# A change to a kernel

A Trainium2 kernel in Tile. Each change is traced through the code before it is run; then its result is given, and at the end why.

## The inputs

From the reference program:

~~~python
kernel_name = 'mk_cond_resid_d4_seqx_r4_21c2b9'
~~~

The reference program's inputs, by name, type and shape:

~~~text
x: float32 [8, 256, 512]
cond_2048: float32 [8, 512]
L0_cond_Wq: float32 [256, 256]
L0_cond_Wo: float32 [256, 256]
L1_cond_W_emb: float32 [512, 1024]
L1_cond_b_emb: float32 [1024]
L1_cond_g_norm: float32 [512]
L1_cond_W_qkv: float32 [512, 1536]
L1_cond_g_q: float32 [32]
L1_cond_g_k: float32 [32]
L1_cond_W_out: float32 [512, 512]
L2_cond_coupling: float32 [512, 512]
L2_cond_bias: float32 [512]
L3_cond_W_ih: float32 [512, 1536]
L3_cond_W_hh: float32 [512, 1536]
L3_cond_b_ih: float32 [1536]
L3_cond_b_hh: float32 [1536]
~~~

## The kernel

This version passes the check below.

~~~python
import math
from contextlib import ExitStack
import concourse.bass as bass
from concourse import mybir
from concourse.masks import make_identity
from concourse._compat import with_exitstack
F32 = mybir.dt.float32
AF = mybir.ActivationFunctionType
ALU = mybir.AluOpType
AX = mybir.AxisListType
PSUM = bass.MemoryType.PSUM
P = 128
B, T, D = 8, 256, 512
NJ = D // P
def attention(ctx, tc, cst, x, cond, wqT, woT, w_emb, b_emb, g_norm, w_qkv, g_q, g_k, w_out, follow):
    nc = tc.nc
    ident = cst["ident"]
    condT = cst["condT"]
    NEG = 1e30
    EPS = 1e-6
    DH = 32
    SC = 1.0 / math.sqrt(DH)
    U = 8
    wp = ctx.enter_context(tc.tile_pool(name="a_w", bufs=1))
    big = ctx.enter_context(tc.tile_pool(name="a_big", bufs=1))
    two = ctx.enter_context(tc.tile_pool(name="a_two", bufs=2))
    sm = ctx.enter_context(tc.tile_pool(name="a_sm", bufs=6))
    first = ExitStack()
    fone = first.enter_context(tc.tile_pool(name="a_fone", bufs=1, side="right"))
    ftwo = first.enter_context(tc.tile_pool(name="a_ftwo", bufs=2, side="right"))
    ps_s = ctx.enter_context(tc.tile_pool(name="a_ps_s", bufs=5, space=PSUM))
    ps_c = ctx.enter_context(tc.tile_pool(name="a_ps_c", bufs=1, space=PSUM))
    def bank(shape, name):
        return ps_s.tile(shape, F32, tag="s", name=name)
    def other_bank(shape, tag, name):
        return ps_c.tile(shape, F32, tag=tag, name=name)
    def line(name):
        return sm.tile([P, D], F32, tag="line", name=name, bufs=6)
    dram = ctx.enter_context(tc.tile_pool(name="a_dram", bufs=1, space=bass.MemoryType.DRAM))
    x2d = {}
    xs, mks = {}, {}
    def load(b):
        xs[b] = two.tile([P, 2, D], F32, tag="x", name=f"x_{b}", bufs=5)
        nc.sync.dma_start(xs[b], x[b].rearrange("(k p) t -> p k t", p=P))
        mks[b] = fone.tile([P, D], F32, tag="mk", name=f"mk_{b}", bufs=2)
        nc.sync.dma_start(mks[b], cond[b].partition_broadcast(P))
    wq_sb = fone.tile([P, 2, 256], F32, name="wq_sb")
    with tc.manual_schedule():
        nc.sync.dma_start(wq_sb, wqT.rearrange("(k p) e -> p k e", p=P))
        load(0)
        cst["rest"]()
        vec = wp.tile([12, P], F32, name="vec")
        nc.sync.dma_start(vec[0:8, :], b_emb.rearrange("(f p) -> f p", p=P))
        nc.sync.dma_start(vec[8:12, :], g_norm.rearrange("(f p) -> f p", p=P))
        gq_sb = wp.tile([P, 1], F32, name="gq_sb")
        gk_sb = wp.tile([P, 1], F32, name="gk_sb")
        for i in range(4):
            nc.sync.dma_start(gq_sb[32 * i : 32 * i + 32, :], g_q.unsqueeze(1))
            nc.sync.dma_start(gk_sb[32 * i : 32 * i + 32, :], g_k.unsqueeze(1))
        wemb = [
            two.tile([P, 2 * D], F32, tag=tag, name=f"wemb_{k}", bufs=bufs)
            for k, (tag, bufs) in enumerate((("qT", 1), ("kT", 1), ("vt", 2), ("vt", 2)))
        ]
        for k in range(NJ):
            nc.sync.dma_start(wemb[k], w_emb[k * P : (k + 1) * P, :])
        load(1)
        wo_sb = fone.tile([P, 2, 256], F32, name="wo_sb")
        nc.sync.dma_start(wo_sb, woT.rearrange("(k p) e -> p k e", p=P))
    wqkv_sb = wp.tile([P, NJ, 3 * D], F32, name="wqkv_sb")
    wout_sb = wp.tile([P, NJ, D], F32, name="wout_sb")
    def load_weights():
        nc.sync.dma_start(wqkv_sb, w_qkv.rearrange("(k p) f -> p k f", p=P))
        nc.sync.dma_start(wout_sb, w_out.rearrange("(k p) f -> p k f", p=P))
    gqs = wp.tile([P, 1], F32, name="gqs")
    mhalf = wp.tile([P, 16], F32, name="mhalf")
    nc.vector.memset(mhalf, -0.5)
    ones = wp.tile([P, P], F32, name="ones")
    nc.vector.memset(ones, 1.0)
    negT = wp.tile([P, NJ, B], F32, name="negT")
    nc.vector.tensor_scalar(negT, condT, NEG, -NEG, ALU.mult, ALU.add)
    mxp0 = [fone.tile([P, NJ, P], F32, name=f"mxp0_{i}") for i in range(2)]
    mxp1 = wp.tile([P, 2, P], F32, name="mxp1")
    for t in (*mxp0, mxp1):
        nc.vector.memset(t, 0.0)
    G = wp.tile([P, NJ, B], F32, name="G")
    shift = wp.tile([P, NJ, B], F32, name="shift")
    vecT = wp.tile([P, 12], F32, name="vecT")
    ssT = wp.tile([P, 8, B], F32, name="ssT")
    def modulation(f):
        if f == 0:
            nc.vector.tensor_scalar_mul(gqs, gq_sb, SC)
            pv = bank([P, 28], "pvs")
            nc.tensor.transpose(pv, cst["vecs"], ident[0:28, 0:28])
            nc.vector.tensor_copy(cst["vecS"], pv)
            pv = bank([P, 12], "pv")
            nc.tensor.transpose(pv, vec, ident[0:12, 0:12])
            nc.vector.tensor_copy(vecT, pv)
        pe = bank([P, 2, B], f"pe_{f}")
        for i in range(2):
            for k in range(NJ):
                nc.tensor.matmul(
                    pe[:, i, :],
                    lhsT=wemb[k][:, (f + i) * P : (f + i + 1) * P],
                    rhs=condT[:, k, :],
                    start=(k == 0),
                    stop=(k == NJ - 1),
                )
        add = vecT[:, f : f + 2].unsqueeze(2).to_broadcast([P, 2, B])
        nc.vector.tensor_tensor(ssT[:, f : f + 2, :], pe, add, ALU.add)
        if f == 6:
            nc.vector.tensor_scalar_add(G, ssT[:, 0:NJ, :], 1.0)
            nc.vector.tensor_tensor(G, G, vecT[:, 8:12].unsqueeze(2).to_broadcast([P, NJ, B]), ALU.mult)
            nc.vector.tensor_copy(shift, ssT[:, NJ:8, :])
    def add_identity():
        for c in range(NJ):
            nc.vector.tensor_add(wout_sb[:, c, c * P : (c + 1) * P], wout_sb[:, c, c * P : (c + 1) * P], ident)
    def values(pc, half, v, exs):
        for k in range(2 * len(exs)):
            for h in range(4):
                nc.tensor.matmul(
                    pc[32 * h : 32 * h + 32, half, :],
                    lhsT=v(k, h) if half == 0 else ones[:, 0:DH],
                    rhs=exs[k // 2][h][:, k % 2, :],
                    start=(k == 0),
                    stop=(k == 2 * len(exs) - 1),
                )
    def weigh(pc, out, n):
        r = sm.tile([P, 256], F32, tag="r", name=f"r_{n}", bufs=2)
        nc.vector.reciprocal(r, pc[:, 1, :])
        nc.vector.tensor_mul(out, pc[:, 0, :], r)
    qms, qtoks, means, scs, bcs, pc0s, ctxTs = {}, {}, {}, {}, {}, {}, {}
    def project(b, e):
        if e == 0:
            qms[b] = ftwo.tile([P, 2, D], F32, tag="qm", name=f"qm_{b}")
            qtoks[b] = ftwo.tile([P, NJ, 256], F32, tag="qtok", name=f"qtok_{b}")
        ps = bank([P, D], f"psq_{b}_{e}")
        for k in range(2):
            nc.tensor.matmul(
                ps, lhsT=wq_sb[:, k, e * P : (e + 1) * P], rhs=xs[b][:, k, :], start=(k == 0), stop=(k == 1)
            )
        nc.vector.tensor_mul(qms[b][:, e, :], ps, mks[b])
        qt = line(f"qt_{b}_{e}")
        means[b, e] = sm.tile([P, 1], F32, tag="mean", name=f"mean_{b}_{e}")
        nc.scalar.activation(qt, ps, AF.Identity, accum_out=means[b, e])
        nc.gpsimd.tensor_scalar_mul(means[b, e], means[b, e], -1.0 / D)
        return qt
    def project_out(b, e, qt):
        pt = bank([P, NJ, P], f"ptq_{b}_{e}")
        for c in range(NJ):
            nc.tensor.transpose(pt[:, c, :], qt[:, c * P : (c + 1) * P], ident)
        nc.scalar.copy(qtoks[b][:, :, e * P : (e + 1) * P], pt)
    def scores0(b, e, kc):
        qm = qms[b]
        ss = [bank([P, D], f"s0_{b}_{e}_{kc}_{h}") for h in range(4)]
        for h in range(4):
            r = 32 * h
            nc.tensor.matmul(
                ss[h], lhsT=qm[r : r + 32, e, kc * P : (kc + 1) * P], rhs=qm[r : r + 32, e, :], start=True, stop=True
            )
        sc = ftwo.tile([P, 4, D], F32, tag="sc", name=f"sc_{b}_{e}_{kc}", bufs=7)
        for h in range(4):
            nc.scalar.copy(sc[:, h, :], ss[h])
        scs[b, e, kc] = sc
    def maxima0(b, e, qc):
        nc.vector.tensor_reduce(
            mxp0[e].rearrange("p q (h i) -> p q h i", i=32)[:, qc, :, 0], scs[b, e, qc], AX.X, ALU.max
        )
    def rows0(b, e):
        pt = bank([P, NJ, P], f"pm0_{b}_{e}")
        for qc in range(NJ):
            nc.tensor.transpose(pt[:, qc, :], mxp0[e][:, qc, :], ident)
        mrow = ftwo.tile([P, D], F32, tag="mrow", name=f"mrow0_{b}_{e}", bufs=1)
        nc.scalar.copy(mrow, pt.rearrange("p q n -> p (q n)"))
        bc = bcs[b, e] = ftwo.tile([P, 4, D], F32, tag="bc", name=f"bc_{b}_{e}", bufs=1)
        row = dram.tile([4, D], F32, tag="row", name=f"row_{b}_{e}", bufs=2)
        nc.sync.dma_start(row, mrow.rearrange("(h i) n -> h i n", i=32)[:, 0, :])
        nc.sync.dma_start(bc, row.rearrange("h n -> (h n)").partition_broadcast(P).rearrange("p (h n) -> p h n", h=4))
    def weights0(b, e, kc):
        sc = scs[b, e, kc]
        nc.vector.tensor_sub(sc, sc, bcs[b, e])
    def exps0(b, e, kc):
        sc = scs[b, e, kc]
        nc.scalar.activation(sc, sc, AF.Exp, bias=negT[:, kc, b : b + 1], scale=SC)
    def values0(b, e, kc):
        if kc == 0:
            if e == 0:
                ctxTs[b] = fone.tile([P, 2, D], F32, tag="ctxT", name=f"ctxT_{b}")
            pc0s[b, e] = [other_bank([P, D], f"c{i}", f"pc0_{b}_{e}_{i}") for i in range(2)]
        sc = scs.pop((b, e, kc))
        for half in range(2):
            for h in range(4):
                o = e * P + h * DH
                nc.tensor.matmul(
                    pc0s[b, e][half][32 * h : 32 * h + 32, :],
                    lhsT=qtoks[b][:, kc, o : o + DH] if half == 0 else ones[:, 0:DH],
                    rhs=sc[:, h, :],
                    start=(kc == 0),
                    stop=(kc == NJ - 1),
                )
    def weigh0(b, e):
        fill = ftwo.tile([P, D], F32, tag="fill", name=f"fill_{b}_{e}", bufs=1)
        nc.gpsimd.tensor_scalar(fill, mks[b], -1.0, means[b, e], ALU.add, ALU.mult)
        cx = ctxTs[b][:, e, :]
        pv, pn = pc0s[b, e]
        for i in range(2):
            t = slice(256 * i, 256 * i + 256)
            r = sm.tile([P, 256], F32, tag="r", name=f"r_0_{b}_{e}_{i}", bufs=2)
            nc.vector.reciprocal(r, pn[:, t])
            nc.vector.scalar_tensor_tensor(cx[:, t], r, 1e30, pv[:, t], ALU.min, ALU.mult)
        nc.gpsimd.tensor_tensor(cx, cx, mks[b], ALU.mult)
        nc.gpsimd.tensor_tensor(cx, cx, fill, ALU.add)
    def masked_out(b):
        for m in range(2):
            ps = bank([P, D], f"pso_{b}_{m}")
            for k in range(2):
                nc.tensor.matmul(
                    ps, lhsT=wo_sb[:, k, m * P : (m + 1) * P], rhs=ctxTs[b][:, k, :], start=(k == 0), stop=(k == 1)
                )
            nc.vector.tensor_add(xs[b][:, m, :], ps, xs[b][:, m, :])
    xhs, xnTs, qTs, kTs, vts, mrows1, exs1, oTs = {}, {}, {}, {}, {}, {}, {}, {}
    def normalize(b):
        ss = sm.tile([P, 2], F32, tag="ss", name=f"ss_{b}")
        xh = [line(f"xh_{b}_{m}") for m in range(2)]
        for m in range(2):
            nc.scalar.activation(xh[m], xs[b][:, m, :], AF.Square, accum_out=ss[:, m : m + 1])
        rr = sm.tile([P, 2], F32, tag="rr", name=f"rr_{b}")
        nc.gpsimd.tensor_scalar(rr, ss, 1.0 / D, EPS, ALU.mult, ALU.add)
        nc.gpsimd.tensor_tensor(rr, rr, mhalf[:, 0:2], ALU.pow)
        for m in range(2):
            nc.scalar.activation(xh[m], xs[b][:, m, :], AF.Copy, scale=rr[:, m : m + 1])
        xhs[b] = xh
    def modulate(b):
        xnT = xnTs[b] = big.tile([P, NJ, 256], F32, tag="xnT", name=f"xnT_{b}")
        xh = xhs[b]
        for c2 in range(2):
            pt = bank([P, 2, 256], f"ptx_{b}_{c2}")
            for i in range(2):
                c = 2 * c2 + i
                for m in range(2):
                    nc.tensor.transpose(pt[:, i, m * P : (m + 1) * P], xh[m][:, c * P : (c + 1) * P], ident)
            for i in range(2):
                c = 2 * c2 + i
                nc.scalar.activation(
                    xnT[:, c, :], pt[:, i, :], AF.Identity, bias=shift[:, c, b : b + 1], scale=G[:, c, b : b + 1]
                )
    def qkv(b, part, m):
        n = f"{b}_{m}_{part}"
        ps = bank([P, D], f"psqkv_{n}")
        for c in range(NJ):
            nc.tensor.matmul(
                ps,
                lhsT=xnTs[b][:, c, m * P : (m + 1) * P],
                rhs=wqkv_sb[:, c, part * D : (part + 1) * D],
                start=(c == 0),
                stop=(c == NJ - 1),
            )
        if part == 2:
            if m == 0:
                vts[b] = two.tile([P, 2, D], F32, tag="vt", name=f"vt_{b}", bufs=2)
            nc.scalar.copy(vts[b][:, m, :], ps)
            return None
        sq = line(f"sq_{n}")
        nc.scalar.activation(sq, ps, AF.Square)
        qr = line(f"qr_{n}")
        nc.scalar.copy(qr, ps)
        return sq, qr
    def qkv_norm(b, part, m, sq, qr):
        n = f"{b}_{m}_{part}"
        s16 = sm.tile([P, 16], F32, tag="s16", name=f"s16_{n}")
        nc.vector.tensor_reduce(s16, sq.rearrange("p (h d) -> p h d", d=DH), AX.X, ALU.add)
        r16 = sm.tile([P, 16], F32, tag="r16", name=f"r16_{n}")
        nc.gpsimd.tensor_scalar(r16, s16, 1.0 / DH, EPS, ALU.mult, ALU.add)
        nc.gpsimd.tensor_tensor(r16, r16, mhalf[:, 0:16], ALU.pow)
        nc.gpsimd.tensor_tensor(
            qr.rearrange("p (h d) -> p h d", d=DH),
            qr.rearrange("p (h d) -> p h d", d=DH),
            r16.unsqueeze(2).to_broadcast([P, 16, DH]),
            ALU.mult,
        )
    def qkv_out(b, part, m, qr):
        pt = bank([P, NJ, P], f"ptqk_{b}_{m}_{part}")
        for c in range(NJ):
            nc.tensor.transpose(pt[:, c, :], qr[:, c * P : (c + 1) * P], ident)
        ts, tag, g = ((qTs, "qT", gqs), (kTs, "kT", gk_sb))[part]
        if m == 0:
            ts[b] = two.tile([P, NJ, 256], F32, tag=tag, name=f"{tag}_{b}", bufs=1)
        nc.scalar.activation(ts[b][:, :, m * P : (m + 1) * P], pt, AF.Copy, scale=g)
    def maxima1(b, c):
        qT, kT = qTs[b], kTs[b]
        ss = []
        for h in range(4):
            n = f"n1_{b}_{c}_{h}"
            ss.append(other_bank([P, 2, 256], f"c{h}", n) if b == B - 1 and h < 2 else bank([P, 2, 256], n))
        for qc in range(2):
            for h in range(4):
                r = 32 * h
                nc.tensor.matmul(
                    ss[h][:, qc, :],
                    lhsT=qT[r : r + 32, c, qc * P : (qc + 1) * P],
                    rhs=kT[r : r + 32, c, :],
                    start=True,
                    stop=True,
                )
        for h in range(4):
            nc.vector.tensor_reduce(mxp1[:, :, 32 * h], ss[h], AX.X, ALU.max)
    def rows1(b, c):
        pt = bank([P, 2, P], f"pm1_{b}_{c}")
        for qc in range(2):
            nc.tensor.transpose(pt[:, qc, :], mxp1[:, qc, :], ident)
        mrows1[b, c] = two.tile([P, 256], F32, tag="mrow1", name=f"mrow1_{b}_{c}")
        nc.scalar.activation(mrows1[b, c], pt.rearrange("p q n -> p (q n)"), AF.Copy, scale=-1.0)
    def weights1(b, c):
        qT, kT, mrow = qTs[b], kTs[b], mrows1[b, c]
        ss = [bank([P, 2, 256], f"s1_{b}_{c}_{h}") for h in range(4)]
        for i in range(2):
            for h in range(4):
                r = 32 * h
                nc.tensor.matmul(
                    ss[h][:, i, :],
                    lhsT=kT[r : r + 32, c, i * P : (i + 1) * P],
                    rhs=qT[r : r + 32, c, :],
                    start=True,
                    stop=False,
                )
            for h in range(4):
                r = 32 * h
                nc.tensor.matmul(
                    ss[h][:, i, :], lhsT=ones[r : r + 1, :], rhs=mrow[r : r + 1, :], start=False, stop=True
                )
        exs1[b, c] = []
        for h in range(4):
            ex = sm.tile([P, 2, 256], F32, tag="ex1", name=f"ex1_{b}_{c}_{h}", bufs=4)
            nc.scalar.activation(ex, ss[h], AF.Exp)
            exs1[b, c].append(ex)
    def values1(b, c):
        if c == 0:
            oTs[b] = big.tile([P, NJ, 256], F32, tag="oT", name=f"oT_{b}")
        pc = other_bank([P, 2, 256], "c2", f"pc1_{b}_{c}")
        for half in range(2):
            values(pc, half, lambda k, h: vts[b][:, k, c * P + h * DH : c * P + (h + 1) * DH], [exs1[b, c]])
        weigh(pc, oTs[b][:, c, :], f"1_{b}_{c}")
    def modulated_out(b, m):
        n = f"{b}_{m}"
        ps = bank([P, D], f"psx2_{n}")
        for c in range(NJ):
            nc.tensor.matmul(
                ps, lhsT=oTs[b][:, c, m * P : (m + 1) * P], rhs=wout_sb[:, c, :], start=(c == 0), stop=(c == NJ - 1)
            )
        x2 = line(f"x2_{n}")
        nc.vector.tensor_tensor(
            x2.rearrange("p (m j i) -> p j m i", j=NJ, m=NJ),
            ps.rearrange("p (j m i) -> p j m i", j=NJ, m=NJ),
            xs[b][:, m, :].rearrange("p (j m i) -> p j m i", j=NJ, m=NJ),
            ALU.add,
        )
        return x2
    def modulated_turn(b, m, x2):
        pt = bank([P, NJ, P], f"ptx2_{b}_{m}")
        for j in range(NJ):
            nc.tensor.transpose(pt[:, j, :], x2[:, j * P : (j + 1) * P], ident)
        if "x2T" in cst:
            nc.scalar.copy(cst["x2T"][:, :, b, m * P : (m + 1) * P], pt)
            return
        o = line(f"x2o_{b}_{m}")
        nc.scalar.copy(o, pt.rearrange("p j n -> p (j n)"))
        x2d[b, m] = dram.tile([P, D], F32, name=f"x2d_{b}_{m}")
        nc.sync.dma_start(x2d[b, m], o)
    PARTS = ((2, 0), (2, 1), (1, 0), (1, 1), (0, 0), (0, 1))
    norms, parts, HEADS, OUT = [], {}, [], []
    for b in range(B):
        per = 2 if b >= B - 2 else 1
        norms.append(U * b + U + (2 if b == B - 1 else 3))
        start = norms[b] + (2 if b != B - 2 else 3)
        for i, part in enumerate(PARTS):
            parts.setdefault(start + i // per, []).append((b, *part))
        HEADS.append(start + len(PARTS) // per)
        OUT.append((HEADS[b] + 6, HEADS[b] + (8 if per == 1 else 7)))
    def at(g, rel, n=1):
        b, r = divmod(g - rel, U)
        return (b, r) if 0 <= b < B and r < n else None
    def heads(g, rel, which=range(B)):
        for b in which:
            if 0 <= g - HEADS[b] - rel < NJ:
                return b, g - HEADS[b] - rel
        return None
    left, due = {}, {}
    def leave(kind):
        for key in [k for k in left if k[0] == kind]:
            yield *key[1:], left.pop(key)
    with tc.manual_schedule():
        for g in range(-5, OUT[-1][1] + 2):
            a0, v0 = at(g, -4, U), at(g, 2, U)
            w1, v1 = heads(g, 1), heads(g, 2)
            a1, early = heads(g, 1, range(B - 2)), heads(g, 0, range(B - 2, B))
            late = a1 is not None or heads(g, 0, range(B - 2)) is not None
            turns = list(leave("qkv"))
            if a1:
                maxima1(*a1)
                if v1:
                    values1(*v1)
                if a := due.pop("weigh", None):
                    weigh0(*a)
            elif a0:
                scores0(a0[0], a0[1] // 4, a0[1] % 4)
            if (a := at(g, -3, U)) and a[1] % 4 == 3 and g > 0 and not a1:
                rows0(a[0], a[1] // 4)
            if v0 and not late:
                values0(v0[0], v0[1] // 4, v0[1] % 4)
            for a in leave("qt"):
                project_out(*a)
            if g == OUT[-1][1] + 1:
                cst["soon"]()
            for a in leave("x2"):
                modulated_turn(*a)
            if g - 1 in norms:
                modulate(norms.index(g - 1))
            if a1 and a0:
                scores0(a0[0], a0[1] // 4, a0[1] % 4)
            if (a := at(g, -3, U)) and a[1] % 4 == 3 and a1:
                rows0(a[0], a[1] // 4)
            if w1:
                rows1(*w1)
            if e0 := at(g, 1, U):
                weights0(e0[0], e0[1] // 4, e0[1] % 4)
                if not late:
                    exps0(e0[0], e0[1] // 4, e0[1] % 4)
            if v0 and not late and v0[1] % 4 == 3:
                weigh0(v0[0], v0[1] // 4)
            if a0 and a0[1] % 4 < 3:
                maxima0(a0[0], a0[1] // 4, a0[1] % 4)
            if a := at(g, -5, 2):
                left["qt", a[0], a[1]] = project(*a)
            if a := at(g, U + 2):
                masked_out(a[0])
            if 3 <= g < 7:
                modulation(2 * g - 6)
            if g == U:
                add_identity()
            if g in norms:
                normalize(norms.index(g))
            made = [(part, qkv(*part)) for part in parts.get(g, ())]
            for b in range(B):
                if g in OUT[b]:
                    m = OUT[b].index(g)
                    left["x2", b, m] = modulated_out(b, m)
            if a0 and a0[1] % 4 == 3:
                maxima0(a0[0], a0[1] // 4, 3)
            if g == -1:
                rows0(0, 0)
            for part, lines in made:
                if lines:
                    qkv_norm(*part, *lines)
                    left["qkv", *part] = lines[1]
            if not w1:
                for a in turns:
                    qkv_out(*a)
            if early:
                maxima1(*early)
            if v1 and not a1:
                values1(*v1)
            if w1:
                weights1(*w1)
                for a in turns:
                    qkv_out(*a)
            if e0 and late:
                exps0(e0[0], e0[1] // 4, e0[1] % 4)
            if v0 and late:
                values0(v0[0], v0[1] // 4, v0[1] % 4)
                if v0[1] % 4 == 3:
                    due["weigh"] = v0[0], v0[1] // 4
            if (a2 := at(g, -7)) and a2[0] > 1:
                load(a2[0])
            if g == -1:
                load_weights()
            if g == U * B + 2:
                first.close()
                follow()
                for (b, m), d in x2d.items():
                    nc.sync.dma_start(
                        cst["x2T"][:, :, b, m * P : (m + 1) * P], d.rearrange("p (j n) -> p j n", j=NJ)
                    )
def scan_weights(pool, nc, cT, w_ih, w_hh):
    tiles = []
    for name, w in (("cT", cT), ("wih", w_ih), ("whh", w_hh)):
        t = pool.tile([P, NJ, w.shape[1]], F32, name=f"{name}_sb")
        for j in range(NJ):
            nc.sync.dma_start(t[32 * j : 32 * j + 32], w.rearrange("(j m i) n -> j i m n", j=NJ, m=NJ)[j])
        tiles.append(t if w.shape[1] == D else t.rearrange("p m (g n) -> p m g n", n=D))
    return tiles
def scans(ctx, tc, cst, bias, b_ih, b_hh, x2T, out):
    nc = tc.nc
    condS = cst["condS"]
    DT, EPSL, ALPHA, BETA, CLAMP = 0.01, 0.08, 0.7, 0.8, 20.0
    A1, A2, A6 = 0.5 * DT, DT, DT / 6.0
    OFF = ALPHA / BETA
    aE = A1 * EPSL
    LM = aE * BETA
    IC = (A1, A1, A2, A6)
    LIN = (1.0 + A1, A1, A2, 1.0 / 3.0 + A6)
    CUB = tuple(c / 3.0 for c in IC)
    WP = (
        -A1,
        -A1 + A1 * LM,
        -A2 + A2 * LM * (1.0 - LM),
        -A6 + A6 * 2.0 * LM * (1.0 - LM + LM * LM),
    )
    EQ = (
        (),
        (1.0 - A1 * aE,),
        (1.0 + A2 * LM * aE, -A2 * aE),
        (
            -1.0 / 3.0 - A6 * 2.0 * LM * LM * aE,
            1.0 / 3.0 + A6 * 2.0 * LM * aE,
            2.0 / 3.0 - A6 * 2.0 * aE,
        ),
    )
    PP = 1.0 - A6 * EPSL * BETA * (
        1.0 + 2.0 * (1.0 - LM) + 2.0 * (1.0 - LM + LM * LM) + 1.0 - 2.0 * LM * (1.0 - LM + LM * LM)
    )
    PQ = (
        A6 * EPSL * (1.0 - BETA * (2.0 * aE - 2.0 * LM * aE + 2.0 * LM * LM * aE)),
        A6 * EPSL * (2.0 - BETA * (2.0 * aE - 2.0 * LM * aE)),
        A6 * EPSL * (2.0 - BETA * 2.0 * aE),
        A6 * EPSL,
    )
    wp = ctx.enter_context(tc.tile_pool(name="s_w", bufs=1))
    st = ctx.enter_context(tc.tile_pool(name="s_st", bufs=3))
    tmp = ctx.enter_context(tc.tile_pool(name="s_tmp", bufs=3))
    chp = ctx.enter_context(tc.tile_pool(name="s_ch", bufs=4))
    two = ctx.enter_context(tc.tile_pool(name="s_two", bufs=2))
    psp = ctx.enter_context(tc.tile_pool(name="s_ps", bufs=1, space=PSUM))
    def rows(j):
        return slice(32 * j, 32 * j + 32)
    cT_sb, wih_sb, whh_sb = cst["weights"]
    vecT = cst["vecS"]
    US = (A1, A1, A2, A6)
    stt = nc.vector.scalar_tensor_tensor
    TS = 4
    LAG = 2 * TS - 1
    US_CH = 16
    HM = NJ // 2
    us, x3T = {}, {}
    def tanh_half(src, half, n):
        tT = tmp.tile([P, HM, B], F32, tag=f"tT{half}", name=f"tT{half}_{n}")
        nc.scalar.activation(tT, src[:, half * HM : (half + 1) * HM, :], AF.Tanh)
        return tT
    q, tT = condS, cst["tanh"]
    ic_ps = [psp.tile([P, P], F32, name=f"ic{i}") for i in range(2)]
    for t in ic_ps:
        nc.vector.memset(t, 0.0)
    ubias = wp.tile([P, 4, NJ], F32, name="ubias")
    for s in range(4):
        nc.vector.tensor_scalar(ubias[:, s, :], vecT[:, 0:NJ], US[s], -US[s] * OFF, ALU.mult, ALU.add)
    p = st.tile([P, NJ, B], F32, tag="p", name="p_init")
    nc.vector.tensor_scalar_add(p, condS, -OFF)
    W = tmp.tile([P, 5, NJ, B], F32, tag="W", name="W_init")
    for s in range(4):
        stt(W[:, s], p, WP[s], ubias[:, s, :].unsqueeze(2).to_broadcast([P, NJ, B]), ALU.mult, ALU.add)
    nc.vector.tensor_scalar_mul(W[:, 4], p, PP)
    for s in range(4):
        stt(W[:, s], x2T[:, :, :, 0], US[s], W[:, s], ALU.mult, ALU.add)
    pg_ps = psp.tile([P, P], F32, name="pg")
    gi_ps = psp.tile([P, 3, P], F32, name="gi")
    idle_ps = psp.tile([P, P], F32, name="idle")
    hqs = psp.tile([P, 2, NJ, B], F32, name="hqs")
    sqmm = psp.tile([P, 2, 2, NJ, B], F32, name="sqmm")
    own = psp.tile([P, 8, NJ, B], F32, name="own")
    tr, nn1, tn, hm = (own[:, i] for i in range(4))
    pgt = own[:, 4:8].rearrange("p m a b -> p m (a b)")
    hzs = [wp.tile([P, NJ, 120], F32, name=f"hz{i}") for i in range(3)]
    gbias = wp.tile([P, 12, 32], F32, name="gbias")
    gis = [wp.tile([P, 16, 32], F32, name=f"gis{i}") for i in range(3)]
    def gru_init(part):
        if part < 3:
            nc.gpsimd.memset(hzs[part], 0.0)
        if part == 3:
            nc.gpsimd.tensor_copy(state3(hzs[0]), condS.unsqueeze(2).to_broadcast([P, NJ, 3, B]))
        if part in (4, 5, 6):
            nc.gpsimd.tensor_copy(
                gis[part - 4][:, 8:12, :], vecT[:, NJ + 20 : NJ + 24].unsqueeze(2).to_broadcast([P, 4, 32])
            )
        if part in (7, 8, 9):
            g = 4 * (part - 7)
            nc.gpsimd.tensor_copy(
                gbias[:, g : g + 4, :], vecT[:, NJ + g : NJ + g + 4].unsqueeze(2).to_broadcast([P, 4, 32])
            )
        if part in (7, 8):
            nc.gpsimd.tensor_tensor(
                gbias[:, g : g + 4, :],
                gbias[:, g : g + 4, :],
                vecT[:, NJ + 12 + g : NJ + 16 + g].unsqueeze(2).to_broadcast([P, 4, 32]),
                ALU.add,
            )
    def state3(hz):
        return hz.rearrange("p k (g x) -> p k g x", x=40)[:, :, :, 0:B]
    def drive(c, s, m):
        if (s, m) == (0, 0):
            us[c] = two.tile([P, US_CH, 4, NJ, B], F32, tag="us", name=f"us_{c}")
        nc.scalar.activation(
            us[c][:, :, s, m, :].rearrange("p t b -> p b t"),
            x2T[:, m, :, c * US_CH : (c + 1) * US_CH],
            AF.Identity,
            bias=ubias[:, s, m : m + 1],
            scale=US[s],
        )
    def scaled(x, coefs):
        c = tmp.tile([P, 4, NJ, B], F32, tag="cx", name="cx", bufs=4)[:, 0 : len(coefs)]
        for i, f in enumerate(coefs):
            nc.scalar.activation(c[:, i], x, AF.Copy, scale=f)
        return c
    def linear_p(t, pt):
        x = tmp.tile([P, 5, NJ, B], F32, tag="W", name=f"W_{t}")
        c = scaled(pt, WP)
        nc.gpsimd.tensor_tensor(x[:, 0:4], c, us[t // US_CH][:, t % US_CH], ALU.add)
        nc.scalar.activation(x[:, 4], pt, AF.Copy, scale=PP)
        return x
    def take(i, x):
        c = scaled(x, [EQ[s][i] for s in range(i + 1, 4)] + [PQ[i]])
        nc.gpsimd.tensor_tensor(W[:, i + 1 : 5], W[:, i + 1 : 5], c, ALU.add)
    def coupling(tT, ps):
        for k in range(NJ):
            for j in range(NJ):
                nc.tensor.matmul(
                    ps[32 * j : 32 * j + B, :],
                    lhsT=tT[k // HM][:, k % HM, :],
                    rhs=cT_sb[:, k, j * P : (j + 1) * P],
                    start=(k == 0),
                    stop=(k == NJ - 1),
                )
    INPUTS = (((0, 0, 3), (1, 0, 1)), ((1, 1, 3), (2, 0, 2)), ((2, 2, 3), (3, 0, 3)), ())
    def input_gates(c, part):
        for k, g0, g1 in INPUTS[part]:
            for j in range(NJ):
                nc.tensor.matmul(
                    gi_ps[rows(j), g0:g1, :],
                    lhsT=x3T[c][:, k, :],
                    rhs=wih_sb[:, k, g0:g1, j * P : (j + 1) * P],
                    start=(k == 0),
                    stop=(k == NJ - 1),
                )
    def input_gate_out(c, g):
        x = tmp.tile([P, NJ, 32], F32, tag="git", name=f"git_{c}_{g}", bufs=2)
        nc.vector.transpose(x.rearrange("p m n -> p (m n)"), gi_ps[:, g, :])
        d = 4 * g if g < 2 else 12
        nc.gpsimd.tensor_tensor(gis[c % 3][:, d : d + 4, :], x, gbias[:, 4 * g : 4 * g + 4, :], ALU.add)
    FILL = ((), ((0, 0, 2),), ((0, 2, 3), (1, 0, 3), (2, 0, 1)), ((2, 1, 3), (3, 0, 3)))
    def gru_products(tau, s):
        for k, g0, g1 in FILL[s]:
            for g in range(g0, g1):
                for j in range(NJ):
                    nc.tensor.matmul(
                        pg_ps[rows(j), :],
                        lhsT=hzs[tau % 3][:, k, 32 * g : 32 * g + 32],
                        rhs=whh_sb[:, k, g, j * P : (j + 1) * P],
                        start=((k, g) == (0, 0)),
                        stop=((k, g) == (NJ - 1, 2)),
                    )
    gru = {}
    def of_step(tau):
        return slice(B * (tau % TS), B * (tau % TS) + B)
    def gru_1(tau):
        nc.vector.transpose(pgt.rearrange("p m n -> p (m n)"), pg_ps)
        v = tmp.tile([P, 12, B], F32, tag="v", name=f"v_{tau}", bufs=2)
        nc.vector.tensor_add(
            v.rearrange("p (g m) b -> p g m b", m=NJ),
            pgt.rearrange("p m (g b) -> p g m b", b=B)[:, 0:3],
            gis[tau // TS % 3].rearrange("p (g m) n -> p g m n", m=NJ)[:, 0:3, :, of_step(tau)],
        )
        nc.scalar.activation(tr, v[:, 0:4, :], AF.Tanh, scale=0.5)
        tz = tmp.tile([P, NJ, B], F32, tag="tz", name=f"tz_{tau}", bufs=2)
        nc.scalar.activation(tz, v[:, 4:8, :], AF.Tanh, scale=0.5)
        z = tmp.tile([P, NJ, B], F32, tag="z", name=f"z_{tau}", bufs=2)
        nc.gpsimd.tensor_scalar(z, tz, 0.5, 0.5, ALU.mult, ALU.add)
        zh = tmp.tile([P, NJ, B], F32, tag="zh", name=f"zh_{tau}", bufs=2)
        nc.gpsimd.tensor_tensor(zh, z, hzs[tau % 3][:, :, 0:B], ALU.mult)
        z1 = tmp.tile([P, NJ, B], F32, tag="z1", name=f"z1_{tau}", bufs=2)
        nc.gpsimd.tensor_scalar(z1, tz, -0.5, 0.5, ALU.mult, ALU.add)
        gru.update(v=v, zh=zh, z1=z1)
    def gru_2(tau):
        stt(nn1, tr, 1.0, gru["v"][:, 8:12, :], ALU.add, ALU.mult)
        nn = tmp.tile([P, NJ, B], F32, tag="nn", name=f"nn_{tau}", bufs=2)
        stt(nn, nn1, 0.5, gis[tau // TS % 3][:, 12:16, of_step(tau)], ALU.mult, ALU.add)
        nc.scalar.activation(tn, nn, AF.Tanh)
    def gru_3():
        nc.vector.tensor_mul(hm, tn, gru["z1"])
    def gru_4(tau):
        hz = hzs[(tau + 1) % 3]
        nc.vector.tensor_tensor(
            state3(hz),
            hm.unsqueeze(2).to_broadcast([P, NJ, 3, B]),
            gru["zh"].unsqueeze(2).to_broadcast([P, NJ, 3, B]),
            ALU.add,
        )
        x = x3T[tau // TS][:, :, of_step(tau)]
        nc.gpsimd.tensor_tensor(x, x, hz[:, :, 0:B], ALU.add)
    def write_out(c):
        o = two.tile([P, NJ, 32], F32, tag="o", name=f"o_{c}")
        nc.vector.transpose(o.rearrange("p m n -> p (m n)"), x3T[c].rearrange("p m n -> p (m n)"))
        for j in range(NJ):
            nc.sync.dma_start(
                out[:, c * TS : (c + 1) * TS, j * P : (j + 1) * P].rearrange("b t n -> t b n"),
                o[rows(j)].rearrange("p m n -> p (m n)"),
            )
    def keep_warm(rounds):
        for k in range(rounds):
            for j in range(NJ):
                nc.tensor.matmul(
                    idle_ps[32 * j : 32 * j + B, :],
                    lhsT=condS[:, k, :],
                    rhs=cT_sb[:, k, j * P : (j + 1) * P],
                    start=True,
                    stop=True,
                )
    with tc.manual_schedule():
        made = []
        for t in range(T + LAG + 1):
            osc = t < T
            tau = t - LAG
            prod, cell = 0 <= tau < T, 1 <= tau <= T
            inp = TS <= t < T + TS
            c, part = t // TS - 1, t % TS
            if osc:
                if t % TS == 0:
                    x3T[t // TS] = chp.tile([P, NJ, 32], F32, tag="x3T", name=f"x3T_{t // TS}")
                qs = q
            for s in range(4):
                n = f"{t}_{s}"
                ic = ic_ps[s % 2]
                if osc:
                    coupling(tT, ic)
                if inp and s == 0:
                    input_gates(c, part)
                if t < T + LAG and (not prod or s == 0) and not (inp and s == 0 and INPUTS[part]):
                    keep_warm(2)
                if not osc and t < T + LAG and s == 3:
                    keep_warm(2)
                if osc:
                    sq, mm, hq = sqmm[:, 0, s % 2], sqmm[:, 1, s % 2], hqs[:, s % 2]
                    nc.scalar.activation(sq, qs, AF.Square, scale=math.sqrt(CUB[s]))
                if cell and s == 0:
                    gru_1(tau - 1)
                if cell and s == 1:
                    gru_2(tau - 1)
                if osc:
                    if s == 3:
                        stt(W[:, 4], qs, PQ[3], W[:, 4], ALU.mult, ALU.add)
                        p = st.tile([P, NJ, B], F32, tag="p", name=f"p_{t}")
                        nc.vector.tensor_scalar(p, W[:, 4], CLAMP - OFF, -CLAMP - OFF, ALU.min, ALU.max)
                    stt(mm, sq, LIN[s], qs, ALU.subtract, ALU.mult)
                if cell and s == 1:
                    gru_3()
                if osc:
                    nc.vector.tensor_sub(hq, W[:, s], mm)
                if cell and s == 1:
                    gru_4(tau - 1)
                if prod:
                    gru_products(tau, s)
                if osc:
                    if s < 3:
                        take(s, qs)
                    if s == 2 and t // US_CH + 1 < T // US_CH:
                        drive(t // US_CH + 1, t % US_CH // NJ, t % NJ)
                    if t == 0 and s < 3:
                        for i in range(*((0, 5), (5, 10), (10, 16))[s]):
                            drive(0, i // NJ, i % NJ)
                    if 0 < t < TS and s > 0:
                        gru_init(3 * t - 3 + s - 1)
                    if t == TS and s == 1:
                        gru_init(9)
                    if s == 3 and t + 1 < T:
                        W_next = linear_p(t + 1, p)
                if s == 3:
                    now, made = made, []
                    if cell and (tau - 1) % TS == TS - 1:
                        made.append((tau - 1) // TS)
                    if not osc:
                        now, made = now + made, []
                    for x in now:
                        write_out(x)
                if inp and (part, s) in ((2, 2), (2, 3), (3, 2)):
                    input_gate_out(c, {(2, 2): 0, (2, 3): 1, (3, 2): 2}[part, s])
                if osc:
                    qn = tmp.tile([P, NJ, B], F32, tag="qn", name=f"qn_{n}", bufs=4)
                    tTn = []
                    for half in range(2):
                        m2 = slice(half * HM, (half + 1) * HM)
                        icT = tmp.tile([P, HM, 32], F32, tag=f"icT{half}", name=f"icT{half}_{n}", bufs=2)
                        nc.vector.transpose(icT.rearrange("p m n -> p (m n)"), ic[:, half * 64 : half * 64 + 64])
                        stt(qn[:, m2, :], icT[:, :, 0:B], IC[s], hq[:, m2, :], ALU.mult, ALU.add)
                        if s < 3 or t + 1 < T:
                            tTn.append(tanh_half(qn, half, n))
                    tT = tTn
                    qs = qn
            if osc:
                q = st.tile([P, NJ, B], F32, tag="q", name=f"q_{t}")
                nc.gpsimd.tensor_scalar(q, qs, CLAMP, -CLAMP, ALU.min, ALU.max)
                if t + 1 < T:
                    W = W_next
                x = x3T[t // TS][:, :, of_step(t)]
                nc.gpsimd.tensor_tensor(x, x2T[:, :, :, t], q, ALU.add)
@with_exitstack
def tile_kernel(
    ctx: ExitStack, tc, x, cond, wqT, woT, w_emb, b_emb, g_norm, w_qkv, g_q, g_k, w_out, cT, bias, w_ih, w_hh, b_ih, b_hh, out
):
    nc = tc.nc
    cp = ctx.enter_context(tc.tile_pool(name="const", bufs=1))
    ident = cp.tile([P, P], F32, name="ident")
    make_identity(nc, ident)
    condT = cp.tile([P, NJ, B], F32, name="condT")
    condS = cp.tile([P, NJ, B], F32, name="condS")
    vecS = cp.tile([P, 28], F32, name="vecS")
    with tc.tile_pool(name="first", bufs=1) as fp, tc.tile_pool(name="first_ps", bufs=1, space=PSUM) as fps:
        cond_sb = fp.tile([B, D], F32, name="cond_sb")
        nc.sync.dma_start(cond_sb, cond)
        pc = fps.tile([P, NJ, B], F32, name="pc")
        for j in range(NJ):
            nc.tensor.transpose(pc[:, j, :], cond_sb[:, j * P : (j + 1) * P], ident[0:B, 0:B])
        nc.vector.tensor_copy(condT, pc)
        cond_p = fp.tile([B, D], F32, name="cond_p")
        nc.vector.tensor_copy(
            cond_p.rearrange("b (m j i) -> b j m i", j=NJ, m=NJ), cond_sb.rearrange("b (j m i) -> b j m i", j=NJ, m=NJ)
        )
        pc2 = fps.tile([P, NJ, B], F32, name="pc2")
        for m in range(NJ):
            nc.tensor.transpose(pc2[:, m, :], cond_p[:, m * P : (m + 1) * P], ident[0:B, 0:B])
        nc.vector.tensor_copy(condS, pc2)
    vec = cp.tile([28, P], F32, name="vecs")
    def rest():
        for r, v in ((0, bias), (4, b_ih), (16, b_hh)):
            for g in range(v.shape[0] // D):
                nc.sync.dma_start(
                    vec[r + 4 * g : r + 4 * g + 4, :].rearrange("m (j i) -> m j i", j=NJ),
                    v[g * D : (g + 1) * D].rearrange("(j m i) -> m j i", j=NJ, m=NJ),
                )
    tanh = cp.tile([P, 2, NJ // 2, B], F32, name="tanh0")
    def soon():
        nc.scalar.activation(tanh, condS.rearrange("p (s m) b -> p s m b", s=2), AF.Tanh)
        cst["tanh"] = [tanh[:, half] for half in range(2)]
    cst = {"soon": soon, "ident": ident, "condT": condT, "condS": condS, "vecS": vecS, "vecs": vec, "rest": rest}
    with ExitStack() as a:
        def follow():
            pool = ctx.enter_context(tc.tile_pool(name="s_weights", bufs=1, side="right", reuse_waits="tile"))
            cst["weights"] = scan_weights(pool, nc, cT, w_ih, w_hh)
            cst["x2T"] = pool.tile([P, NJ, B, T], F32, name="x2T")
        attention(a, tc, cst, x, cond, wqT, woT, w_emb, b_emb, g_norm, w_qkv, g_q, g_k, w_out, follow)
    with ExitStack() as s:
        scans(s, tc, cst, bias, b_ih, b_hh, cst["x2T"], out)
_INS = [
    ("x", False),
    ("cond_2048", False),
    ("L0_cond_Wq", True),
    ("L0_cond_Wo", True),
    ("L1_cond_W_emb", False),
    ("L1_cond_b_emb", False),
    ("L1_cond_g_norm", False),
    ("L1_cond_W_qkv", False),
    ("L1_cond_g_q", False),
    ("L1_cond_g_k", False),
    ("L1_cond_W_out", False),
    ("L2_cond_coupling", True),
    ("L2_cond_bias", False),
    ("L3_cond_W_ih", False),
    ("L3_cond_W_hh", False),
    ("L3_cond_b_ih", False),
    ("L3_cond_b_hh", False),
]
def kernel(**inputs):
    import numpy as np
    import concourse.bacc as bacc
    import concourse.tile as tile
    from concourse.bass_utils import run_bass_kernel_spmd
    nc = bacc.Bacc("TRN2", target_bir_lowering=False, num_devices=1)
    arrays, args = {}, []
    for name, transposed in _INS:
        a = np.asarray(inputs[name])
        a = np.ascontiguousarray(a.T if transposed else a)
        arrays[f"in_{name}"] = a
        args.append(nc.dram_tensor(f"in_{name}", a.shape, mybir.dt.from_np(a.dtype), kind="ExternalInput").ap())
    args.append(nc.dram_tensor("out_0", (B, T, D), F32, kind="ExternalOutput").ap())
    with tile.TileContext(nc) as tc:
        tile_kernel(tc, *args)
    r = run_bass_kernel_spmd(nc, [arrays], core_ids=[0])
    return r.results[0]["out_0"]
~~~

## The check

Each version is built for the chip and then run in the instruction-level simulator with its race detector on. The run must end, and the outputs must be finite and agree with the reference within bounds. A version can fail by a data race, a semaphore race, a deadlock, NaN or inf, wrong values, a read of memory that it has not written, or a refusal by the build. The simulator fills memory that was never written with NaN and refuses most reads of bytes that still belong to an earlier tile. Tile gives a tile its slot at its first write; tiles of one tag take their slots in the order in which the code first writes them, while other ready work may be reordered; a deadlock over slots is found when the kernel is built.

## Change 1, to the kernel above

~~~diff
--- before.py
+++ after.py
@@ -370,11 +370,11 @@
     for b in range(B):
         per = 2 if b >= B - 2 else 1
         norms.append(U * b + U + (2 if b == B - 1 else 3))
-        start = norms[b] + (2 if b != B - 2 else 3)
+        start = norms[b] + (1 if b == B - 1 else 2)
         for i, part in enumerate(PARTS):
             parts.setdefault(start + i // per, []).append((b, *part))
         HEADS.append(start + len(PARTS) // per)
-        OUT.append((HEADS[b] + 6, HEADS[b] + (8 if per == 1 else 7)))
+        OUT.append((HEADS[b] + 6, HEADS[b] + (8 if per == 1 else 7 if b == B - 2 else 6)))
     def at(g, rel, n=1):
         b, r = divmod(g - rel, U)
         return (b, r) if 0 <= b < B and r < n else None
~~~

### Trace

1. Hunk, line 1: `start` becomes `norms[b] + 1` for b=7 and `norms[b] + 2` otherwise (b=6 was +3). It moves `parts` and `HEADS` of the last two batches, so the tags `qT`, `kT`, `vt`, `xnT`, `oT`, `line`, `ex1` and the `s` banks.
   Hunk, line 2: the second entry of `OUT[b]` becomes `HEADS+8` for b<6, `HEADS+7` for b=6 and `HEADS+6` for b=7. It steers `modulated_out` and the trip count.

2. Numbers. `norms` is 8b+11 for b<7 (b=6: 59) and 66 for b=7.
   b=5 is unchanged: parts 53..58, `HEADS` 59, `OUT` (65, 67).
   b=6: parts 61, 62, 63; `HEADS` 64 (was 65); `OUT` (70, 71).
   b=7: parts 67, 68, 69; `HEADS` 70 (was 71); `OUT` (76, 76).
   The loop runs to `OUT[-1][1] + 1` = 77, and `soon` falls there.

3. Is `xnT_7` ready for `qkv(7, 2, 0)` at g=67? `if g - 1 in norms` runs `modulate(7)` at 67, ahead of `made = [...]`. `masked_out(7)` and `normalize(7)` run at 66 in that order. `xnT_6` was last read at 63. Closed.

4. Single-slot `kT` and `qT`: K parts of b=6 are made at 62, so `qkv_out(6,1,*)` falls at 63, where w1=(5,3). `if not w1` skips it, and it is placed after `weights1(5,3)`, the last reader of `kT_5`. `qT_6` is written at 64, before `early` calls `maxima1(6,0)`. For b=7, K goes out at 69, after `weights1(6,3)` at 68, and Q at 70 before `maxima1(7,0)`. Closed.

5. `line`, six slots: at g=63 two `qr` from 62 still wait for `qkv_out`, while four new lines are written. The two `sq` of 62 were released by their `tensor_reduce`, and the older `xh` and `x2o` lines are done, so four slots are free. Two live plus four new is six. It fits when slots come from the free ones. `vt_7` reuses the slot of `vt_5`, last read by `values1(5,3)` at 64. Closed.

6. `oT` has one slot. `values1(6,0)` now falls at 66 and first writes `oT_6` in `weigh`, yet `modulated_out(5,1)` reads `oT_5` at 67. Is this a cycle? VectorE stands at that `tensor_mul` until TensorE finishes `modulated_out(5,1)`. TensorE work in between: `weights1(6,1)`, `rows1(6,2)`, `modulate(7)`, `qkv(7,2,*)`.
   - `mxp1` for `rows1(6,2)` comes from `maxima1(6,2)` at 66, placed before `values1`.
   - `masked_out(7)`, which feeds `normalize(7)`, also precedes the stall on VectorE.
   - The `s` banks in this stretch are emptied by `nc.scalar` copies and exps.
   Nothing there needs VectorE work behind the stalled multiply, so TensorE reaches the last read of `oT_5` and the slot frees. The code has a like order elsewhere: `rows0(b,1)` writes the one-slot `bc` before `weights0(b,0,3)` reads the old one, in the same trip. A stall, with no cycle found. For b=7, `oT_7` is written at 72, after `OUT[6]` ends at 71.

7. Does b=7 emit both output halves? The lines are `if g in OUT[b]:` and `m = OUT[b].index(g)`. With `OUT[7] = (76, 76)`, g=76 matches once per trip, and `index(76)` returns 0. Only `modulated_out(7, 0)` is called; `left["x2", 7, 1]` is never set. At 77, `leave("x2")` yields only (7, 0), so `modulated_turn(7, 1, ...)` never runs.

8. Is there another writer of `cst["x2T"][:, :, 7, 128:256]`? The other writes are the DMAs over `x2d.items()` at g=66, holding only halves turned before `x2T` existed; (7,1) is not among them. No memset of `x2T` is printed. Those bytes are unwritten.

9. Who reads them? `drive(c, s, m)` reads `x2T[:, m, :, c*16:(c+1)*16]` for all b. `drive(8, 0, 0)`, issued at t=112, covers columns 128..143, b=7 included. Later `x2T[:, :, :, t]` is read for t≥128. The first read is certain.

10. What lies there? `x2T` is in `s_weights`, `side="right"`, opened after `first.close()`. The weights take 8+24+24 KiB and `x2T` 32 KiB, 88 KiB in all. The closed right pools held about 100 KiB (`sc` alone 56 KiB). Thus the missing half lies over bytes last written by earlier tiles, and the read is of stale data rather than fresh NaN.

11. Weighing: the `oT` stall is the only build risk and shows no cycle. The missing half of batch 7 is certain on every schedule and is met at `drive(8, ...)`. The forecast is a refused read of memory this tile never wrote; NaN reaching the output is the second possibility.

Verdict before the run: it reads memory that it has not written, or goes out of bounds (chance of passing: 2 in 100).

### Result

The version read memory that it had not written, or went out of bounds.

~~~text
RuntimeError: Attempt to read data for sbuf tensor x2T_5349 (id: 611) accessed memory that's potentially conflicting with
  - bc_7_1_4716 (line 174, id: 539)
~~~

## Trying a fix

Step 7 found this fault. The message's `x2T_5349` is the tile whose batch-7 second half `OUT[7] = (76, 76)` leaves unwritten; `bc_7_1_4716` is an earlier right-side tile under those bytes. A repair must emit every m whose entry equals g, keeping both at 76.

~~~diff
--- before.py
+++ after.py
@@ -441,7 +441,7 @@
             made = [(part, qkv(*part)) for part in parts.get(g, ())]
             for b in range(B):
-                if g in OUT[b]:
-                    m = OUT[b].index(g)
-                    left["x2", b, m] = modulated_out(b, m)
+                for m in range(2):
+                    if g == OUT[b][m]:
+                        left["x2", b, m] = modulated_out(b, m)
             if a0 and a0[1] % 4 == 3:
                 maxima0(a0[0], a0[1] // 4, 3)
~~~

At g=76 both `modulated_out(7, 0)` and `modulated_out(7, 1)` run, after `values1(7, 3)` at 75; at 77 both are turned into `x2T`, so every column of batch 7 is written. Two `line` slots of six and two `s` banks of five are wanted at once, which fit. The `oT` stall of step 6 already got past the build. What remains is a fault in the scans that the refused read hid, which looks unlikely. Chance of passing: 93 in 100.

The patched version passed the check.

The run confirms that mending the dispatch is enough in the simulator; the patched version was not run on a chip. The patch cures the fault and gives up no line of the change. That a repair must keep both entries at 76 is too strong: `HEADS[b] + 7` as batch 7's second entry would also part the two halves, at the price of one of the two trips that the change removes (the loop's last g goes from 79 to 77, and would be 78).

## Why change 1 failed

The deciding rule comes from the check and the message: the simulator refuses most reads of bytes that still belong to an earlier tile, and it refused this one. Distinct entries in `OUT[7]`, (77, 78) in the earlier kernel, protected these lines, since `index` could then return 1. The message does not print the reading instruction; by the code's order `drive(8, 0, 0)` reaches those columns first. A chip would be harmed too (not run): the code shows no write of those columns, so the scan would use leftover bytes.

The trace in hindsight. The forecast was right. Steps 7 to 9 decided it, and they hold. Step 10's sums, 88 KiB and about 100 KiB (16 + 84), recount, and the message confirms where it placed the hole.

Step 6's open doubt, the one-slot `oT` stall, is settled by the build reaching the simulator and by the patched version, which keeps the same schedule: `values1(6,0)` at 66, `modulated_out(5,1)` at 67. The orders of steps 3 to 5 likewise stand in that version. Step 5 rested on a guess about slot choice ("when slots come from the free ones"); the pass shows that the lines fit, not how their slots were chosen.

To carry over. When a schedule change moves two pieces of work into one trip, check whether the dispatch can emit more than one match; a lookup with `.index`, for one, finds only the first of equal entries. Then look for the writer of each slice that the lost piece would have filled.
